# A change to a kernel

A Trainium2 kernel in raw Bass. Each change is traced through the code before it is run; then its result is given, and at the end why.

## The inputs

The reference program's inputs, by name, type and shape:

~~~text
x: float32 [8, 256, 256]
ctx_768: float32 [8, 77, 192]
L0_xattn_Wq: float32 [256, 256]
L0_xattn_bq: float32 [256]
L0_xattn_Wk: float32 [192, 256]
L0_xattn_bk: float32 [256]
L0_xattn_Wv: float32 [192, 256]
L0_xattn_bv: float32 [256]
L0_xattn_Wo: float32 [256, 256]
L0_xattn_bo: float32 [256]
L0_ffn_wr: float32 [256, 8]
L0_ffn_br: float32 [8]
L0_ffn_w1: float32 [8, 256, 1024]
L0_ffn_b1: float32 [8, 1024]
L0_ffn_w2: float32 [8, 1024, 256]
L0_ffn_b2: float32 [8, 256]
L1_xattn_Wq: float32 [256, 512]
L1_xattn_Wk: float32 [192, 512]
L1_xattn_Wv: float32 [192, 512]
L1_xattn_Wo: float32 [512, 256]
L1_xattn_bo: float32 [256]
L1_ffn_router_w: float32 [256, 8]
L1_ffn_w0_kernel: float32 [8, 256, 1368]
L1_ffn_w1_kernel: float32 [8, 256, 1368]
L1_ffn_wo_kernel: float32 [8, 1368, 256]
~~~

## The kernel

This version passes the check below. Parts that the changes do not touch are left out, as marked.

~~~python
from contextlib import ExitStack
import concourse.bass as bass
from concourse import mybir
F32 = mybir.dt.float32
F16 = mybir.dt.float16
U32 = mybir.dt.uint32
ALU = mybir.AluOpType
ACT = mybir.ActivationFunctionType
AX = mybir.AxisListType.X
P = 128
NB = 8
TPB = 2
NT = NB * TPB
D = 256
DC = D // P
CK = 77
CC = 192
CR = 96
E = 8
# ... lines 20 to 25 left out
SL = NB * CAP
ST = 256
SLT = NT * P // ST + E - 1
EPS = 1e-5
CLAMP = 10000.0
# ... lines 31 to 36 stand in the diff
C_ID, C_TRI, C_ONE, C_REV, C_ROW, C_J, C_K, C_TOK, C_HM0, C_HM1 = 0, 128, 256, 384, 512, 640, 768, 832, 848, 856
C_END = 858
V_BQ, V_BK, V_BV, V_BO0, V_BO1, V_BR, V_WR0, V_WR1 = 0, 2, 4, 260, 516, 772, 780, 796
V_END = 812
def build(nc, x, ctx_t, consts, vecs, b1c, b2w, wq0, wk0, wv0, wo0, wq1, wk1, wv1, wo1, f0w1, f0w2, f1w0, f1w1, f1wo, out):
    slots0 = nc.dram_tensor("slots0", (SLT * ST, D), F32, kind="Internal").ap()
    slots1 = nc.dram_tensor("slots1", (E * SL + 2 * NT * P, D), F32, kind="Internal").ap()
    y0 = nc.dram_tensor("y0_rows", (SLT * ST, D), F32, kind="Internal").ap()
    y1 = nc.dram_tensor("y1_rows", (E * SL, D), F32, kind="Internal").ap()
    ctx = ExitStack()
    with ctx:
        def sb(name, shape, dt=F32):
            return ctx.enter_context(nc.sbuf_tensor(name, shape, dt))
        sems = {}
        def sem(name):
            if name not in sems:
                sems[name] = ctx.enter_context(nc.semaphore(name))
            return sems[name]
        x_sb = sb("x_sb", [P, NT * D])
        cst = sb("cst", [P, C_END])
        vec = sb("vec", [P, V_END])
        aw = sb("aw", [P, 16 * D])
        xt = sb("xt", [P, 2, 2, DC * SL], F16)
        xns = sb("xns", [P, NT * D])
# ... lines 61 to 63 left out
        b2t = sb("b2t", [P, 2, D])
        texp = sb("texp", [P, NT], U32)
        si = sb("si", [P, 2, NT], U32)
        stage = sb("stage", [P, 2, FC1 * D])
        W1 = 2 * DC * F1 + FC1 * D
# ... lines 69 to 75 stand in the diff
        mv = sb("mv", [P, NT * 2])
        rstd = sb("rstd", [P, NT])
        y_sb = sb("y_sb", [P, 4 * D])
        hid = sb("hid", [P, 2, 4 * P])
# ... lines 80 to 85 stand in the diff
        lg = sb("lg", [P, NT * E])
        gt = sb("gt", [P, 12, NT * E])
        gs = sb("gs", [P, 12, NT])
        gi = sb("gi", [P, 2, NT], U32)
        ps = ctx.enter_context(nc.psum_tensor("ps", [P, 8, 512], F32))
        ident = cst[:, C_ID:C_ID + P]
        tri = cst[:, C_TRI:C_TRI + P]
        ones = cst[:, C_ONE:C_ONE + P]
        def xtile(t):
            return x_sb[:, bass.ds(t * D, D)] if not isinstance(t, int) else x_sb[:, t * D:(t + 1) * D]
        def cols(tensor, start, n):
            return tensor[:, bass.ds(start, n)] if not isinstance(start, int) else tensor[:, start:start + n]
        def free(eng, s, count):
            if not isinstance(count, int) or count > 0:
                eng.wait_ge(s, count)
        def three(eng, out_ap, a, b, first, last, shared=False):
            eng.matmul(out_ap, a[0], b[0], start=first, stop=False, skip_group_check=shared)
            eng.matmul(out_ap, a[0], b[1], start=False, stop=False, skip_group_check=shared)
            return eng.matmul(out_ap, a[1], b[0], start=False, stop=last, skip_group_check=shared)
        class Attention:
            def __init__(self, n, heads, dh, weights, mask_col, clip, bias):
# ... lines 107 to 117 left out
                self.hb = 4 if n else 16
                self.pvb = 2 if n else 6
                self.scale = float(dh) ** -0.5
                flat = arena[:, :, :, :].rearrange("p a b c -> p (a b c)").bitcast(F32)
                nk = NB * heads * CK
# ... lines 123 to 130 stand in the diff
                end = at + 2 * DC * i
                self.kf = [flat[:, end + c * NB * CK:end + (c + 1) * NB * CK] for c in range(2)]
                def pair(tensor, rows, start, k, n):
                    return [tensor[0:rows, start + s * k * n:start + (s + 1) * k * n].rearrange("p (k n) -> p k n", k=k)
# ... lines 135 to 144 left out
                self.splits = ((self.ctx_t, self.ctx_s, XS), (self.wk, self.wks, WS), (self.wv, self.wvs, WS),
                               (self.wq, self.wqs, WS), (self.wo, self.wos, WS))
            def s(self, name):
                return sem(f"att{self.n}_{name}")
        att = [
            Attention(0, 16, 16, (wk0, wv0, wq0, wo0), C_HM0, True, True),
# ... lines 151 to 170 stand in the diff
            eng.reciprocal(rstd[:, :], rstd[:, :]).then_inc(sem("ln_rs"), 1)
            eng.wait_ge(sem("ln_rs"), n + 1)
        def ln_stats_scalar(eng, n):
            eng.wait_ge(sem("ln_ve"), n + 1)
            eng.activation(rstd[:, :], rstd[:, :], ACT.Sqrt).then_inc(sem("ln_sq"), 1)
        def normalize(eng, dst, t):
            return eng.tensor_scalar(dst, xtile(t), cols(mv, t * 2, 1), cols(rstd, t, 1), ALU.subtract, ALU.mult)
        def att_loads(eng, a):
            eng.dma_start(a.ctx_t, ctx_t).then_inc(a.s("w"), 16)
            for dst, src in zip((a.wk, a.wv, a.wq, a.wo), a.weights):
# ... lines 181 to 188 stand in the diff
                    for k in range(2):
# ... lines 190 to 217 stand in the diff
            for c in range(a.nc):
                eng.wait_ge(a.s("k"), c + 1)
                if c >= 2:
                    eng.wait_ge(a.s("km"), (c - 1) * a.hpc)
                src = ps[:, 0:2, 0:NB * CK // 2]
                dst = a.kf[c % 2].rearrange("p (h n) -> p h n", h=2)
                if a.bias:
                    ins = eng.activation(dst, src, ACT.Identity, bias=bqk[:, 2 + c:3 + c], scale=QS / (WS * XS))
# ... lines 226 to 256 stand in the diff
            for t in range(NT):
                if t >= 2:
                    eng.wait_ge(a.s("xt"), t - 1)
                normalize(eng, xn[:, t % 2, :], t).then_inc(a.s("xn"), 1)
                eng.wait_ge(a.s("xn"), t + 1)
                eng.tensor_tensor(xtile(t), xtile(t), vec[:, vb:vb + D], ALU.add).then_inc(a.s("xb"), 1)
        AHEAD = 3
        def over_tiles(eng, parts):
            def step(i, u):
                for offset, part in parts:
                    v = u + offset
                    if not isinstance(i, int) or 0 <= 2 * i + v < NT:
                        part(i + v // 2, v % 2)
            for s in range(-AHEAD, 2):
                step(s // 2, s % 2)
            with eng.Fori(1, (NT - AHEAD) // 2) as i:
                step(i, 0)
                step(i, 1)
            for s in range((NT - AHEAD) // 2 * 2, NT + 1):
                step(s // 2, s % 2)
        def ahead(t, n):
            return min(t + n, NT) if isinstance(t, int) else t + n
        def att_tensor(eng, a):
            G = a.groups
            def turn_x(i, u):
                t = i * 2 + u
                eng.wait_ge(a.s("xn"), t + 1)
                for c in range(DC):
                    mm = eng.transpose(ps[:, 7, c * P:(c + 1) * P], xn[:, u, c * P:(c + 1) * P], ident)
# ... lines 286 to 291 stand in the diff
                        mm = three(eng, ps[:, 4, c * P:(c + 1) * P], [w[:, k, c * P:(c + 1) * P] for w in a.wqs],
                                   [xt[:, 0, s, k * P:(k + 1) * P] for s in range(2)], k == 0, k == DC - 1)
                mm.then_inc(a.s("q"), 1)
            def scores(i, u):
                t = i * 2 + u
# ... lines 297 to 303 stand in the diff
                        mm = three(eng, ps[:, m // a.ppb, m % a.ppb * a.w:(m % a.ppb + 1) * a.w],
# ... lines 305 to 314 stand in the diff
                        eng.wait_ge(a.s("pts"), t * G + (g - 1))
                    for j in range(4):
                        h = 4 * g + j
                        mm = eng.transpose(ps[0:CK, 6 + g % 2, j * P:(j + 1) * P], p_exp[:, h * CK:(h + 1) * CK], ident)
                    mm.then_inc(a.s("pt"), 1)
            def weighted(i, u):
# ... lines 321 to 332 stand in the diff
                eng.wait_ge(a.s("on"), t + 1)
                eng.wait_ge(a.s("ql"), ahead(t, 3))
                for c in range(a.nc):
                    mm = eng.transpose(ps[:, 4, c * P:(c + 1) * P], o_n[:, c * P:(c + 1) * P], ident)
                mm.then_inc(a.s("ot"), 1)
            def project(i, u):
                t = i * 2 + u
                eng.wait_ge(a.s("ol"), t + 1)
                free(eng, a.s("x"), t)
                for c in range(a.nc):
                    mm = three(eng, ps[:, 5, 0:D], [o[:, 1, c * P:(c + 1) * P] for o in (hh, hl)],
                               [w[:, c, :] for w in a.wos], c == 0, c == a.nc - 1)
# ... lines 345 to 354 stand in the diff
                eng.wait_ge(a.s("xh"), t + 1)
                free(eng, a.s("q"), t)
                eng.scalar_tensor_tensor(out=xt[:, 0, 1, 0:D], in0=ps[:, 7, 0:D], scalar=XS, in1=xt[:, 0, 0, 0:D],
                                         op0=ALU.mult, op1=ALU.subtract).then_inc(a.s("xl"), 1)
            def softmax(i, u):
# ... lines 360 to 390 stand in the diff
                free(eng, a.s("sc"), t)
                if a.bias:
                    ins = eng.tensor_tensor(hl[:, 0, 0:a.inner], qf[:, 0:a.inner], hh[:, 0, 0:a.inner], ALU.subtract)
                else:
                    ins = eng.scalar_tensor_tensor(out=hl[:, 0, 0:a.inner], in0=ps[:, 4, 0:a.inner], scalar=QS / (WS * XS),
                                                   in1=hh[:, 0, 0:a.inner], op0=ALU.mult, op1=ALU.subtract)
                ins.then_inc(a.s("ql"), 1)
            def average(i, u):
                t, nv = i * 2 + u, a.dh + 1
                eng.wait_ge(a.s("pv"), t + 1)
                free(eng, a.s("ot"), t)
                nb = H // a.hb
                pv = ps[:, a.pvb:a.pvb + nb, 0:a.hb * nv].rearrange("p k (h n) -> p k h n", n=nv)
                r3 = rec[:, 0:H].rearrange("p (k h) -> p k h", k=nb)
                dst = o_n[:, 0:a.inner].rearrange("p (k h n) -> p k h n", k=nb, n=a.dh)
                eng.reciprocal(r3, pv[:, :, :, a.dh]).then_inc(a.s("rec"), 1)
                eng.wait_ge(a.s("rec"), t + 1)
                for k in range(nb):
                    ins = eng.tensor_tensor(dst[:, k], pv[:, k, :, 0:a.dh],
                                            r3[:, k].unsqueeze(2).to_broadcast([P, a.hb, a.dh]), ALU.mult)
                ins.then_inc(a.s("on"), 1)
            def o_lo(i, u):
                t = i * 2 + u
                eng.wait_ge(a.s("oh"), t + 1)
# ... lines 415 to 434 stand in the diff
                if a.bias:
                    free(eng, a.s("ql"), t)
                    for c in range(a.nc):
                        ins = eng.activation(qf[:, c * P:(c + 1) * P], ps[:, 4, c * P:(c + 1) * P], ACT.Identity,
                                             bias=bqk[:, c:c + 1], scale=QS / (WS * XS))
                    ins.then_inc(a.s("qf"), 1)
                    eng.wait_ge(a.s("qf"), t + 1)
                free(eng, a.s("sc"), t)
                if a.bias:
                    ins = eng.activation(hh[:, 0, 0:a.inner], qf[:, 0:a.inner], ACT.Copy)
                else:
                    ins = eng.activation(hh[:, 0, 0:a.inner], ps[:, 4, 0:a.inner], ACT.Copy, scale=QS / (WS * XS))
# ... lines 447 to 462 stand in the diff
            for t in range(NT):
                normalize(eng, xns[:, t * D:(t + 1) * D], t).then_inc(sem("rt_xn"), 1)
            for t in range(NT):
                eng.wait_ge(sem("rt_l"), n * NT + t + 1)
                dst, src = lg[:, t * E:(t + 1) * E], ps[:, 6 + t % 2, 0:E]
                if n == 0:
                    ins = eng.tensor_tensor(dst, src, vec[:, V_BR:V_BR + E], ALU.add)
                else:
                    ins = eng.tensor_copy(dst, src)
                ins.then_inc(sem("rt_lb"), 1)
            eng.wait_ge(sem("rt_lb"), (n + 1) * NT)
        def route_tensor(eng, n):
            at = V_WR1 if n else V_WR0
            wr = vec[:, at:at + DC * E].rearrange("p (k e) -> p k e", k=DC)
# ... lines 477 to 505 stand in the diff
            return ap.unsqueeze(1).to_broadcast([P, NT, E])
        def g3(k):
            return gt[:, k, :].rearrange("p (t e) -> p t e", e=E)
        def c3(at):
# ... lines 510 to 512 left out
        class Chain:
            def __init__(self, eng, name):
                self.eng, self.sem, self.n = eng, sem(name), 0
            def __call__(self, ins):
                self.n += 1
                ins.then_inc(self.sem, 1)
# ... lines 519 to 525 left out
        def prefix(eng, ch, src, ping, pong, width, block):
            step = block
            while step < width:
                ch(eng.tensor_copy(ping[:, 0:step], src[:, 0:step]))
                ch(eng.tensor_tensor(ping[:, step:width], src[:, step:width], src[:, 0:width - step], ALU.add))
                src, ping, pong = ping, pong, ping
# ... lines 532 to 534 left out
        def gate0_vector(eng):
# ... lines 536 to 560 left out
            eng.sem_inc(sem("route0"), 1)
        def gate0_tensor(eng):
            eng.wait_ge(sem("oh0"), 1)
            eng.matmul(ps[:, 0, 0:NT * E], tri, gt[:, 1, :], start=True, stop=True)
            eng.matmul(ps[:, 1, 0:NT * E], ones, gt[:, 1, :], start=True, stop=True).then_inc(sem("rank"), 1)
        sem("gmax"), sem("gexp"), sem("oh1"), sem("p1"), sem("m1k"), sem("p2"), sem("route1")
        def gate1_vector(eng):
            ch = Chain(eng, "gate1")
            ch(eng.reduce_max(gs[:, 0, :], lg3, AX))
            eng.tensor_tensor(g3(0), lg3, bcast(gs[:, 0, :]), ALU.subtract).then_inc(sem("gmax"), 1)
# ... lines 571 to 578 left out
            eng.sem_inc(sem("oh1"), 1)
            def kept(bank, m, dst):
                for par in range(2):
                    src = ps[:, bank + par, 0:NB * E].rearrange("p (g e) -> p g e", e=E)
# ... lines 583 to 594 stand in the diff
                ch(eng.reduce_sum(gs[:, 4, :], g3(m), AX))
                ch(eng.tensor_scalar(gs[:, 6, :], gs[:, 4, :], -1.0, 1.0, ALU.mult, ALU.add))
                ch(eng.tensor_scalar(gs[:, 7, :], cst[:, C_TOK:C_TOK + NT], float(E * SL + c * NT * P), None, ALU.add))
                ch(eng.tensor_tensor(gs[:, 7, :], gs[:, 7, :], gs[:, 6, :], ALU.mult))
                ch(eng.tensor_tensor(gs[:, 7, :], gs[:, 7, :], gs[:, 5, :], ALU.add))
# ... lines 600 to 606 stand in the diff
            def o(b):
                return ps[:, b, 0:NB * E].rearrange("p (g e) -> p g e", e=E)
            eng.wait_ge(sem("oh1"), 1)
            eng.matmul(o(0), tri, view(3, 0), start=True, stop=True)
            eng.matmul(o(1), ones, view(3, 0), start=True, stop=False)
            eng.matmul(o(1), tri, view(3, 1), start=False, stop=True).then_inc(sem("p1"), 1)
            eng.wait_ge(sem("m1k"), 1)
# ... lines 614 to 619 left out
            eng.matmul(o(3), tri, view(4, 1), start=False, stop=True).then_inc(sem("p2"), 1)
        def gate1_scalar(eng):
            eng.wait_ge(sem("gmax"), 1)
            eng.activation(gt[:, 1, :], gt[:, 0, :], ACT.Exp).then_inc(sem("gexp"), 1)
        sem("zeros"), sem("zfill"), sem("scat0"), sem("scat1")
        for r in range(4):
            sem(f"back0_{r}"), sem(f"back1_{r}"), sem(f"back2_{r}")
# ... lines 627 to 635 stand in the diff
        def gather_pool(eng, which, rows, index, buf):
            for t in range(NT):
                eng.indirect_dma_start(out=buf[:, t * D:(t + 1) * D], out_offset=None, in_=rows,
                                       in_offset=bass.IndirectOffsetOnAxis(ap=index[:, t:t + 1], axis=0))\
# ... lines 640 to 648 left out
        def steps(eng, n, units, pairs, single, step):
# ... lines 650 to 657 left out
        U0 = FC0 // 2
# ... lines 659 to 711 left out
            def turn(j, landed, par):
                eng.wait_ge(sem(f"f0_dx{par}"), landed)
                free(eng, sem("f0_xlo"), j)
                for s in range(2):
                    for c in range(DC):
                        mm = eng.transpose(ps[:, 2, c * ST + s * P:c * ST + (s + 1) * P],
                                           xs[:, par, s * D + c * P:s * D + (c + 1) * P], ident)
                mm.then_inc(sem("f0_tr"), 1)
# ... lines 720 to 747 left out
                mm.then_inc(sem("f0_y"), 1)
# ... lines 749 to 755 left out
            eng.sem_inc(sem("f0_y"), 1)
# ... lines 757 to 780 left out
                free(eng, sem("f0_y"), u)
# ... lines 782 to 786 left out
                    free(eng, sem("f0_y"), j * U0 + 1 if not isinstance(j, int) or j else 0)
# ... lines 788 to 796 left out
        def ffn0_vector(eng):
# ... lines 798 to 807 left out
            def result(i, k):
                par = (k // U0 - 1) % 2
                u, j = i * (2 * U0) + (k - 1), i * 2 + (k // U0 - 1)
                eng.wait_ge(sem("f0_y"), u + 2)
                eng.wait_ge(sem("f0_out"), (j + 1) * 16)
                eng.wait_ge(sem(f"f0_db{par}"), i * 32 + 32 * ((k // U0 - 1) // 2 + 1))
                for s in range(2):
                    ins = eng.scalar_tensor_tensor(out=y_sb[:, (par * 2 + s) * D:(par * 2 + s + 1) * D],
                                                   in0=ps[:, 4 + 2 * par + s, 0:D], scalar=1.0 / (WS * HS0),
                                                   in1=b2t[:, par, :], op0=ALU.mult, op1=ALU.add)
                ins.then_inc(sem("f0_yx"), 1)
            def step(i, k):
# ... lines 820 to 822 left out
                eng.scalar_tensor_tensor(out=hl[:, k % 2, :], in0=hid[:, k % 2, :], scalar=HS0, in1=hh[:, k % 2, :],
                                         op0=ALU.mult, op1=ALU.subtract).then_inc(sem("f0_lo"), 1)
# ... lines 825 to 830 left out
            eng.sem_inc(sem("f0_lo"), 1)
            eng.sem_inc(sem("f0_yx"), 2)
            eng.sem_inc(sem("f0_out"), 32)
# ... lines 834 to 836 left out
            last = steps(eng, 0, U0, SLT // 2, True, step)
            result(last, 3 * U0)
        def ffn0_add(eng):
            for t in range(NT):
# ... lines 841 to 846 stand in the diff
        MAIN = (FC1 - 1) * D
        def ffn1_slice(f):
            if f < 8:
# ... lines 850 to 854 left out
        def ffn1_loads(eng):
            def piece(i, k):
                q, e = k % 3, i * 2 + k // 3
                src = (f1w0, f1w1, f1wo)[q]
                src = src[e:e + 1] if isinstance(e, int) else src[bass.ds(e, 1)]
# ... lines 860 to 863 left out
                if q < 2:
                    eng.dma_start(stage[:, k % 2, 0:DC * F1].rearrange("p (k n) -> p k n", n=F1),
                                  src.rearrange("e (k p) n -> p (e k) n", p=P)).then_inc(sem(f"f1_st{k % 2}"), 16)
# ... lines 867 to 878 left out
            def turn(e, landed):
                eng.wait_ge(sem("f1_dx"), landed)
                free(eng, sem("f1_xlo"), e)
                for c in range(DC):
                    for s in range(4):
                        mm = eng.transpose(ps[:, 6 + c, s * P:(s + 1) * P], xs4[:, s * D + c * P:s * D + (c + 1) * P], ident)
                mm.then_inc(sem("f1_tr"), 1)
# ... lines 886 to 994 left out
        def ffn1_vector(eng):
# ... lines 996 to 1007 left out
            def step(i, k):
# ... lines 1009 to 1022 left out
                eng.tensor_tensor(hl[0:m, k % 2, :], hid[0:m, k % 2, :], hh[0:m, k % 2, :],
                                  ALU.subtract).then_inc(sem("f1_lo"), 1)
            eng.sem_inc(sem("f1_m"), 1)
            eng.sem_inc(sem("f1_lo"), 1)
# ... lines 1027 to 1031 left out
        def ffn1_add(eng):
            for t in range(NT):
                if t % 4 == 0:
                    eng.wait_ge(sem(f"back1_{t // 4}"), 64)
                eng.scalar_tensor_tensor(out=xtile(t), in0=xns[:, t * D:(t + 1) * D], scalar=gs[:, 2, t:t + 1],
                                         in1=xtile(t), op0=ALU.mult, op1=ALU.add).then_inc(sem("add1"), 1)
# ... lines 1038 to 1040 left out
                eng.scalar_tensor_tensor(out=xtile(t), in0=back2[:, t * D:(t + 1) * D], scalar=gs[:, 3, t:t + 1],
                                         in1=xtile(t), op0=ALU.mult, op1=ALU.add).then_inc(sem("add2"), 1)
# ... lines 1043 to 1047 left out
                   .then_inc(sem("xout"), 16)
            eng.wait_ge(sem("xout"), 16 * (NT // 4))
        sem("load"), sem("xload"), sem("xout")
        block = ctx.enter_context(nc.Block())
# ... lines 1052 to 1063 stand in the diff
                sp.dma_start(rows.rearrange("(k p) n -> p k n", p=P), y_sb[:, 0:D].unsqueeze(1).to_broadcast([P, n, D]))\
                  .then_inc(sem("zfill"), 16)
            sp.wait_ge(att[0].s("wl"), 5)
            att_loads(sp, att[1])
            ffn0_loads(sp)
            sp.wait_ge(att[1].s("wl"), 5)
            ffn1_loads(sp)
            x_stores(sp)
            for name, count in (("f0_out", 16 * SLT + 32), ("f1_out", 16 * E + 16), ("scat0", 16 * NT), ("scat1", 32 * NT)):
                sp.wait_ge(sem(name), count)
        @block.gpsimd
        def _(pool):
# ... lines 1076 to 1085 stand in the diff
                    pool.wait_ge(sem("f0_out"), 16 * SLT + 32)
                    gather_pool(pool, 0, y0, gi[:, 0, :], xns)
            pool.wait_ge(sem("f1_out"), 16 * E + 16)
            gather_pool(pool, 1, y1, gi[:, 0, :], xns)
            gather_pool(pool, 2, y1, gi[:, 1, :], back2)
# ... lines 1091 to 1104 stand in the diff
            gate1_scalar(act)
# ... lines 1106 to 1124 stand in the diff
            ffn1_add(dve)
        @block.tensor
        def _(pe):
            pe.wait_ge(sem("load"), 32)
# ... lines 1129 to 1133 left out
            pe.wait_ge(sem("f0_yx"), SLT + 2)
# ... lines 1135 to 1139 left out
def kernel(**inputs):
# ... lines 1141 to 1146 left out
    def cols(v):
        return v.reshape(-1, P).T
# ... lines 1149 to 1152 left out
    consts = np.concatenate([
        p[:, None] == p[None, :],
        p[:, None] < p[None, :],
        np.ones((P, P)),
        wide((np.zeros((NT, 1)) + (E - e)).reshape(1, -1)),
        wide((e * SL + (t // TPB) * CAP).reshape(1, -1)),
# ... lines 1159 to 1164 left out
    vecs = np.ascontiguousarray(np.concatenate([
        cols(g["L0_xattn_bq"]), cols(g["L0_xattn_bk"]),
        wide(g["L0_xattn_bv"]), wide(g["L0_xattn_bo"]), wide(g["L1_xattn_bo"]), wide(g["L0_ffn_br"]),
        chunks(g["L0_ffn_wr"], P).reshape(P, -1), chunks(g["L1_ffn_router_w"], P).reshape(P, -1),
    ], axis=1))
# ... lines 1170 to 1189 left out
~~~

## The check

Each version is built for the chip and then run in the instruction-level simulator with its race detector on. The run must end, and the outputs must be finite and agree with the reference within bounds. A version can fail by a data race, a semaphore race, a deadlock, NaN or inf, wrong values, a read of memory that it has not written, or a refusal by the build. The simulator fills memory that was never written with NaN and refuses most reads of bytes that still belong to an earlier tile.

## Change 1, to the kernel above

~~~diff
--- before.py
+++ after.py
@@ -31,6 +31,8 @@
 WS = 128.0
 XS = 64.0
 QS = 4.0
+VS = 8.0
+PS = 1024.0
 OS = 8.0
 HS0 = 8.0
 HS1 = 1.0 / 32
@@ -69,7 +71,7 @@
         arena = sb("arena", [P, 2, 2, W1], F16)
         s_exp = sb("s_exp", [P, 16 * CK])
         p_exp = sb("p_exp", [P, 16 * CK])
-        xnt = sb("xnt", [P, 2, D])
+        xnt = sb("xnt", [P, 4, D])
         red = sb("red", [P, 16])
         rec = sb("rec", [P, 16])
         st6 = sb("st6", [P, NT, 6])
@@ -80,6 +82,7 @@
         hga = sb("hga", [P, 2, 4 * P])
         o_n, qf = hid[:, 0, :], hga[:, 0, :]
         xn = sb("xn", [P, 2, D])
+        bvs = sb("bvs", [1, D])
         bqk = sb("bqk", [P, 4])
         hh = sb("hh", [P, 2, 4 * P], F16)
         hl = sb("hl", [P, 2, 4 * P], F16)
@@ -123,8 +126,9 @@
                 nv = NB * heads * (dh + 1)
                 half = arena[:, :, :, :].rearrange("p a b c -> p (a b c)")
                 self.kms = [half[:, s * nk:(s + 1) * nk] for s in range(2)]
-                self.v = flat[0:CK, nk:nk + nv]
-                self.pt = flat[0:CK, nk + nv:nk + nv + heads * P]
+                self.vs = [half[0:CK, 2 * nk + s * nv:2 * nk + (s + 1) * nv] for s in range(2)]
+                at = 2 * (nk + nv)
+                self.pts = [half[0:CK, at + s * heads * P:at + (s + 1) * heads * P] for s in range(2)]
                 self.ctx_t = stage[0:CR, 0, 0:2 * NB * CK].rearrange("p (k n) -> p k n", k=2)
                 i = self.inner
                 at = nk + nv + heads * P
@@ -151,20 +155,22 @@
             Attention(1, 8, 64, (wk1, wv1, wq1, wo1), C_HM1, False, False),
         ]
         for a in att:
-            for name in ("w", "wh", "wl", "k", "kf", "kh", "km", "v", "vs", "ones", "xn", "xb", "xt", "xh", "xl", "q",
-                         "qh", "ql", "sc", "clip", "max", "p", "pt", "pts", "pv", "rec", "on", "ot", "oh", "ol",
-                         "pr", "x") + (("qf", "sub") if a.clip else ()):
+            for name in ("w", "wh", "wl", "k", "kf", "kh", "km", "v", "vh", "vs", "ones", "xn", "xb", "xt", "xh", "xl", "q",
+                         "qh", "ql", "sc", "max", "p", "pt", "ph", "pts", "pv", "rec", "on", "ot", "oh", "ol",
+                         "pr", "x") + (("qf", "sub", "neg") if a.clip else ("sub",)):
                 a.s(name)
         sem("bias")
         for name in ("st", "mv", "ve", "sq", "rs"):
             sem(f"ln_{name}")
-        def ln_stats_vector(eng, n, wait_x):
-            wait_x()
-            for t in range(NT):
-                eng.bn_stats(st6[:, t, :], xtile(t)).then_inc(sem("ln_st"), 1)
-            for t in range(NT):
-                eng.wait_ge(sem("ln_st"), n * NT + t + 1)
-                eng.bn_aggr(mv[:, 2 * t:2 * t + 2], st6[:, t, :]).then_inc(sem("ln_mv"), 1)
+        def ln_tile(eng, n, t, done):
+            eng.wait_ge(done, t + 1)
+            dst = st6[:, t:t + 1, :] if isinstance(t, int) else st6[:, bass.ds(t, 1), :]
+            eng.bn_stats(dst.rearrange("p a n -> p (a n)"), xtile(t)).then_inc(sem("ln_st"), 1)
+        def ln_aggregate(eng, n, t):
+            eng.wait_ge(sem("ln_st"), t + (n * NT + 1))
+            src = st6[:, t:t + 1, :] if isinstance(t, int) else st6[:, bass.ds(t, 1), :]
+            eng.bn_aggr(cols(mv, t * 2, 2), src.rearrange("p a n -> p (a n)")).then_inc(sem("ln_mv"), 1)
+        def ln_finish_vector(eng, n):
             eng.wait_ge(sem("ln_mv"), (n + 1) * NT)
             eng.tensor_scalar(rstd[:, :], mv[:, 1:2 * NT:2], EPS, None, ALU.add).then_inc(sem("ln_ve"), 1)
             eng.wait_ge(sem("ln_sq"), n + 1)
@@ -181,8 +187,7 @@
                 eng.dma_start(dst, src).then_inc(a.s("w"), 16)
         def att_kv_tensor(eng, a):
             half = NB * CK // 2
-            eng.wait_ge(a.s("wl"), 2)
-            for c in range(a.nc):
+            def keys(c):
                 if c:
                     eng.wait_ge(a.s("kf"), c)
                 for h in range(2):
@@ -190,28 +195,40 @@
                         mm = three(eng, ps[:, h, 0:half], [w[:, k, c * P:(c + 1) * P] for w in a.wks],
                                    [w[:, k, h * half:(h + 1) * half] for w in a.ctx_s], k == 0, k == 1)
                 mm.then_inc(a.s("k"), 1)
+            eng.wait_ge(a.s("wl"), 2)
+            keys(0)
+            keys(1)
             eng.wait_ge(a.s("wl"), 3)
+            if a.bias:
+                eng.wait_ge(sem("bias"), 1)
             for b in range(NB):
                 if b >= 2:
                     eng.wait_ge(a.s("vs"), b - 1)
+                dst = ps[0:CK, 2 + b % 2, 0:a.inner]
                 for k in range(2):
-                    mm = three(eng, ps[0:CK, 2 + b % 2, 0:a.inner], [w[:, k, b * CK:(b + 1) * CK] for w in a.ctx_s],
-                               [w[:, k, :] for w in a.wvs], k == 0, k == 1)
+                    mm = three(eng, dst, [w[:, k, b * CK:(b + 1) * CK] for w in a.ctx_s],
+                               [w[:, k, :] for w in a.wvs], k == 0, k == 1 and not a.bias)
+                if a.bias:
+                    mm = eng.matmul(dst, ones[0:1, 0:CK], bvs[0:1, :], start=False, stop=True)
                 mm.then_inc(a.s("v"), 1)
-        def values(eng, a, b):
-            eng.wait_ge(a.s("v"), b + 1)
-            dst = a.v.rearrange("p (b h n) -> p b h n", b=NB, h=a.H)[:, b, :, 0:a.dh]
-            src = ps[0:CK, 2 + b % 2, 0:a.inner].rearrange("p (h n) -> p h n", n=a.dh)
+            for c in range(2, a.nc):
+                keys(c)
+        def att_split_scalar(eng, a):
+            eng.wait_ge(a.s("w"), 80)
+            for src, dst, scale in a.splits:
+                eng.activation(dst[0], src, ACT.Copy, scale=scale).then_inc(a.s("wh"), 1)
+        def att_split_vector(eng, a):
             if a.bias:
-                bv = vec[0:CK, V_BV:V_BV + a.inner].rearrange("p (h n) -> p h n", n=a.dh)
-                ins = eng.scalar_tensor_tensor(out=dst, in0=src, scalar=1.0 / (WS * XS), in1=bv, op0=ALU.mult, op1=ALU.add)
-            else:
-                ins = eng.activation(dst, src, ACT.Copy, scale=1.0 / (WS * XS))
-            ins.then_inc(a.s("vs"), 1)
+                eng.tensor_scalar(bvs[:, :], vec[0:1, V_BV:V_BV + D], WS * XS, None, ALU.mult)
+                eng.tensor_scalar(bqk[:, :], vec[:, V_BQ:V_BQ + 4], QS, None, ALU.mult).then_inc(sem("bias"), 1)
+            for n, (src, dst, scale) in enumerate(a.splits):
+                eng.wait_ge(a.s("wh"), n + 1)
+                eng.scalar_tensor_tensor(out=dst[1], in0=src, scalar=scale, in1=dst[0], op0=ALU.mult,
+                                         op1=ALU.subtract).then_inc(a.s("wl"), 1)
+        def value_views(a, b):
+            dst = [v.rearrange("p (b h n) -> p b h n", b=NB, h=a.H)[:, b, :, 0:a.dh] for v in a.vs]
+            return dst, ps[0:CK, 2 + b % 2, 0:a.inner].rearrange("p (h n) -> p h n", n=a.dh)
         def att_kv_scalar(eng, a):
-            for n, (src, dst, scale) in enumerate(a.splits):
-                eng.wait_ge(a.s("w"), 80)
-                eng.activation(dst[0], src, ACT.Copy, scale=scale).then_inc(a.s("wh"), 1)
             kmh = a.kms[0].rearrange("p (b h n) -> p b h n", b=NB, h=a.H)
             if a.bias:
                 eng.wait_ge(sem("bias"), 1)
@@ -226,31 +243,30 @@
                 else:
                     ins = eng.activation(dst, src, ACT.Copy, scale=QS / (WS * XS))
                 ins.then_inc(a.s("kf"), 1)
+                if c == 1:
+                    for b in range(NB):
+                        dst, src = value_views(a, b)
+                        eng.wait_ge(a.s("v"), b + 1)
+                        eng.activation(dst[0], src, ACT.Copy, scale=VS / (WS * XS)).then_inc(a.s("vh"), 1)
                 eng.wait_ge(a.s("kf"), c + 1)
                 for j in range(a.hpc):
                     eng.activation(kmh[:, :, c * a.hpc + j, :], a.kf[c % 2].rearrange("p (b n) -> p b n", b=NB), ACT.Copy,
                                    scale=cst[:, a.mask_col + j:a.mask_col + j + 1]).then_inc(a.s("kh"), 1)
-            if not a.bias:
-                for b in range(NB):
-                    values(eng, a, b)
         def att_kv_vector(eng, a):
-            if a.bias:
-                eng.tensor_scalar(bqk[:, :], vec[:, V_BQ:V_BQ + 4], QS, None, ALU.mult).then_inc(sem("bias"), 1)
-            for n, (src, dst, scale) in enumerate(a.splits):
-                eng.wait_ge(a.s("wh"), n + 1)
-                eng.scalar_tensor_tensor(out=dst[1], in0=src, scalar=scale, in1=dst[0], op0=ALU.mult,
-                                         op1=ALU.subtract).then_inc(a.s("wl"), 1)
             kmh, kml = (k.rearrange("p (b h n) -> p b h n", b=NB, h=a.H) for k in a.kms)
             for c in range(a.nc):
+                if c == 1:
+                    for b in range(NB):
+                        dst, src = value_views(a, b)
+                        eng.wait_ge(a.s("vh"), b + 1)
+                        eng.scalar_tensor_tensor(out=dst[1], in0=src, scalar=VS / (WS * XS), in1=dst[0], op0=ALU.mult,
+                                                 op1=ALU.subtract).then_inc(a.s("vs"), 1)
                 for j in range(a.hpc):
                     h = c * a.hpc + j
                     eng.wait_ge(a.s("kh"), h + 1)
                     eng.scalar_tensor_tensor(out=kml[:, :, h, :], in0=a.kf[c % 2].rearrange("p (b n) -> p b n", b=NB),
                                              scalar=cst[:, a.mask_col + j:a.mask_col + j + 1], in1=kmh[:, :, h, :],
                                              op0=ALU.mult, op1=ALU.subtract).then_inc(a.s("km"), 1)
-            if a.bias:
-                for b in range(NB):
-                    values(eng, a, b)
         def att_prepare_pool(eng, a):
             vb = V_BO1 if a.n else V_BO0
             eng.wait_ge(sem("ln_rs"), 2 * a.n + 1)
@@ -286,6 +302,7 @@
                 mm.then_inc(a.s("xt"), 1)
             def queries(i, u):
                 t = i * 2 + u
+                free(eng, a.s("ol"), t - 2)
                 eng.wait_ge(a.s("xl"), t + 1)
                 for c in range(a.nc):
                     for k in range(DC):
@@ -297,7 +314,7 @@
                 if isinstance(t, int) and t == 0:
                     eng.wait_ge(a.s("km"), a.H)
                 eng.wait_ge(a.s("ql"), t + 1)
-                free(eng, a.s("clip"), t)
+                free(eng, a.s("sub"), t)
                 for c in range(a.nc):
                     for h in range(a.per):
                         m = c * a.per + h
@@ -305,10 +322,16 @@
                                    [q[:, 0, c * P:(c + 1) * P] for q in (hh, hl)],
                                    [cols(k, i * (a.H * CK) + m * a.w, a.w) for k in a.kms], True, True)
                 mm.then_inc(a.s("sc"), 1)
-            def turn_p(i, u):
-                t = i * 2 + u
-                eng.wait_ge(a.s("p"), t + 1)
-                for g in range(G):
+            def turn_p_first(i, u):
+                turn_p(i, u, range(2))
+            def turn_p_rest(i, u):
+                turn_p(i, u, range(2, G))
+            def turn_p(i, u, groups):
+                t = i * 2 + u
+                for g in groups:
+                    if g == 0:
+                        eng.wait_ge(a.s("p"), t + 1)
+                        free(eng, a.s("on"), t)
                     if g == 1:
                         eng.wait_ge(a.s("xl"), ahead(t, AHEAD))
                     if g >= 2:
@@ -321,12 +344,12 @@
                 t, nv = i * 2 + u, a.dh + 1
                 if isinstance(t, int) and t == 0:
                     eng.wait_ge(a.s("vs"), NB)
-                    eng.wait_ge(a.s("ones"), 1)
+                    eng.wait_ge(a.s("ones"), 2)
                 eng.wait_ge(a.s("pts"), t * G + G)
                 for h in range(a.H):
-                    mm = eng.matmul(ps[:, a.pvb + h // a.hb, (h % a.hb) * nv:(h % a.hb + 1) * nv],
-                                    a.pt[:, h * P:(h + 1) * P], cols(a.v, i * (a.H * nv) + h * nv, nv),
-                                    start=True, stop=True)
+                    mm = three(eng, ps[:, a.pvb + h // a.hb, (h % a.hb) * nv:(h % a.hb + 1) * nv],
+                               [p[:, h * P:(h + 1) * P] for p in a.pts],
+                               [cols(v, i * (a.H * nv) + h * nv, nv) for v in a.vs], True, True)
                 mm.then_inc(a.s("pv"), 1)
             def turn_o(i, u):
                 t = i * 2 + u
@@ -345,10 +368,10 @@
                 mm.then_inc(a.s("pr"), 1)
             eng.wait_ge(a.s("wl"), len(a.splits))
             eng.wait_ge(a.s("vs"), NB)
-            over_tiles(eng, ((1, scores), (-1, project), (0, turn_p), (2, queries), (0, weighted), (3, turn_x), (0, turn_o)))
+            over_tiles(eng, ((0, turn_p_first), (-1, turn_o), (2, queries), (-1, project), (0, turn_p_rest), (2, scores),
+                             (0, weighted), (3, turn_x)))
         def att_vector(eng, a):
             H = a.H
-            s3 = s_exp[:, 0:H * CK].rearrange("p (h n) -> p h n", n=CK)
             lim = CLAMP / a.scale * QS * QS
             def x_lo(i, u):
                 t = i * 2 + u
@@ -360,31 +383,43 @@
                 t = i * 2 + u
                 eng.wait_ge(a.s("sc"), t + 1)
                 free(eng, a.s("p"), t)
+                hpb = H // a.banks
+                s4 = ps[:, 0:a.banks, 0:hpb * CK].rearrange("p k (h n) -> p k h n", n=CK)
+                sx = s_exp[:, 0:H * CK].rearrange("p (k h n) -> p k h n", k=a.banks, n=CK)
+                r4 = red[:, 0:H].rearrange("p (k h) -> p k h", k=a.banks)
+                eng.reduce_max(r4, s4, AX).then_inc(a.s("max"), 1)
+                steps = 2 if a.clip else 1
+                eng.wait_ge(a.s("max"), t * steps + 1)
                 if a.clip:
-                    eng.tensor_scalar(s_exp[:, 0:H * CK].rearrange("p (k n) -> p k n", k=a.banks),
-                                      ps[:, 0:a.banks, 0:a.w], lim, -lim, ALU.min, ALU.max).then_inc(a.s("clip"), 1)
-                    eng.wait_ge(a.s("clip"), t + 1)
-                    eng.reduce_max(red[:, 0:H], s3, AX).then_inc(a.s("max"), 1)
-                    eng.wait_ge(a.s("max"), t + 1)
-                    eng.tensor_tensor(s3, s3, red[:, 0:H].unsqueeze(2).to_broadcast([P, H, CK]),
-                                      ALU.subtract).then_inc(a.s("sub"), 1)
-                else:
-                    hpb = H // a.banks
-                    s4 = ps[:, 0:a.banks, 0:hpb * CK].rearrange("p k (h n) -> p k h n", n=CK)
-                    sx = s_exp[:, 0:H * CK].rearrange("p (k h n) -> p k h n", k=a.banks, n=CK)
-                    r4 = red[:, 0:H].rearrange("p (k h) -> p k h", k=a.banks)
-                    eng.reduce_max(r4, s4, AX).then_inc(a.s("max"), 1)
-                    eng.wait_ge(a.s("max"), t + 1)
-                    for k in range(a.banks):
-                        ins = eng.tensor_tensor(sx[:, k], s4[:, k], r4[:, k].unsqueeze(2).to_broadcast([P, hpb, CK]),
-                                                ALU.subtract)
-                    ins.then_inc(a.s("clip"), 1)
+                    eng.tensor_scalar(red[:, 0:H], red[:, 0:H], lim, -lim, ALU.min, ALU.max).then_inc(a.s("max"), 1)
+                    eng.wait_ge(a.s("max"), t * 2 + 2)
+                for k in range(a.banks):
+                    m = r4[:, k].unsqueeze(2).to_broadcast([P, hpb, CK])
+                    if a.clip:
+                        ins = eng.scalar_tensor_tensor(out=sx[:, k], in0=s4[:, k], scalar=-lim, in1=m, op0=ALU.max,
+                                                       op1=ALU.subtract)
+                    else:
+                        ins = eng.tensor_tensor(sx[:, k], s4[:, k], m, ALU.subtract)
+                ins.then_inc(a.s("sub"), 1)
+            def p_lo_first(i, u):
+                p_lo(i, u, range(2))
+            def p_lo_rest(i, u):
+                p_lo(i, u, range(2, a.groups))
+            def p_lo(i, u, groups):
+                t = i * 2 + u
+                for g in groups:
+                    eng.wait_ge(a.s("ph"), t * a.groups + (g + 1))
+                    cut = slice(g * 4 * P, (g + 1) * 4 * P)
+                    eng.scalar_tensor_tensor(out=a.pts[1][:, cut], in0=ps[0:CK, 6 + g % 2, :], scalar=PS,
+                                             in1=a.pts[0][:, cut], op0=ALU.mult, op1=ALU.subtract).then_inc(a.s("pts"), 1)
             def add(i, u):
                 t = i * 2 + u
                 eng.wait_ge(a.s("pr"), t + 1)
                 eng.wait_ge(a.s("xb"), t + 1)
                 eng.scalar_tensor_tensor(out=xtile(t), in0=ps[:, 5, 0:D], scalar=1.0 / (WS * OS), in1=xtile(t),
                                          op0=ALU.mult, op1=ALU.add).then_inc(a.s("x"), 1)
+            def stats(i, u):
+                ln_tile(eng, 2 * a.n + 1, i * 2 + u, a.s("x"))
             def q_lo(i, u):
                 t = i * 2 + u
                 eng.wait_ge(a.s("qh"), t + 1)
@@ -415,20 +450,27 @@
                 free(eng, a.s("pr"), t)
                 eng.scalar_tensor_tensor(out=hl[:, 1, 0:a.inner], in0=ps[:, 4, 0:a.inner], scalar=OS,
                                          in1=hh[:, 1, 0:a.inner], op0=ALU.mult, op1=ALU.subtract).then_inc(a.s("ol"), 1)
-            over_tiles(eng, ((2, x_lo), (1, softmax), (-1, add), (2, q_lo), (0, average), (0, o_lo)))
+            over_tiles(eng, ((1, softmax), (-1, o_lo), (0, p_lo_first), (2, q_lo), (0, p_lo_rest), (-1, add),
+                             (0, average), (-1, stats), (3, x_lo)))
+            for t in range(NT):
+                ln_aggregate(eng, 2 * a.n + 1, t)
         def att_scalar(eng, a):
             def x_hi(i, u):
                 t = i * 2 + u
                 eng.wait_ge(a.s("xt"), t + 1)
                 free(eng, a.s("q"), t)
                 eng.activation(xt[:, 0, 0, 0:D], ps[:, 7, 0:D], ACT.Copy, scale=XS).then_inc(a.s("xh"), 1)
-            def turned(i, u):
-                t = i * 2 + u
-                for g in range(a.groups):
+            def p_hi_first(i, u):
+                p_hi(i, u, range(2))
+            def p_hi_rest(i, u):
+                p_hi(i, u, range(2, a.groups))
+            def p_hi(i, u, groups):
+                t = i * 2 + u
+                for g in groups:
                     eng.wait_ge(a.s("pt"), t * a.groups + (g + 1))
                     free(eng, a.s("pv"), t)
-                    eng.activation(a.pt[:, g * 4 * P:(g + 1) * 4 * P], ps[0:CK, 6 + g % 2, :], ACT.Copy)\
-                       .then_inc(a.s("pts"), 1)
+                    eng.activation(a.pts[0][:, g * 4 * P:(g + 1) * 4 * P], ps[0:CK, 6 + g % 2, :], ACT.Copy, scale=PS)\
+                       .then_inc(a.s("ph"), 1)
             def q_hi(i, u):
                 t = i * 2 + u
                 eng.wait_ge(a.s("q"), t + 1)
@@ -447,16 +489,21 @@
                 ins.then_inc(a.s("qh"), 1)
             def exponential(i, u):
                 t = i * 2 + u
-                eng.wait_ge(a.s("sub" if a.clip else "clip"), t + 1)
+                eng.wait_ge(a.s("sub"), t + 1)
                 free(eng, a.s("pt"), t * a.groups)
-                eng.activation(p_exp[:, 0:a.H * CK], s_exp[:, 0:a.H * CK], ACT.Exp, scale=a.scale / (QS * QS))\
-                   .then_inc(a.s("p"), 1)
+                if a.clip:
+                    eng.activation(p_exp[:, 0:a.H * CK], s_exp[:, 0:a.H * CK], ACT.Relu, scale=-1.0).then_inc(a.s("neg"), 1)
+                    eng.wait_ge(a.s("neg"), t + 1)
+                    ins = eng.activation(p_exp[:, 0:a.H * CK], p_exp[:, 0:a.H * CK], ACT.Exp, scale=-a.scale / (QS * QS))
+                else:
+                    ins = eng.activation(p_exp[:, 0:a.H * CK], s_exp[:, 0:a.H * CK], ACT.Exp, scale=a.scale / (QS * QS))
+                ins.then_inc(a.s("p"), 1)
             def o_hi(i, u):
                 t = i * 2 + u
                 eng.wait_ge(a.s("ot"), t + 1)
                 free(eng, a.s("pr"), t)
                 eng.activation(hh[:, 1, 0:a.inner], ps[:, 4, 0:a.inner], ACT.Copy, scale=OS).then_inc(a.s("oh"), 1)
-            over_tiles(eng, ((2, x_hi), (0, turned), (2, q_hi), (1, exponential), (0, o_hi)))
+            over_tiles(eng, ((0, p_hi_first), (-1, o_hi), (2, q_hi), (0, p_hi_rest), (1, exponential), (3, x_hi)))
         for name in ("xn", "t", "xf", "l", "lb"):
             sem(f"rt_{name}")
         def route_vector(eng, n):
@@ -477,29 +524,30 @@
             eng.wait_ge(att[n].s("x"), NT)
             def turn(t):
                 eng.wait_ge(sem("rt_xn"), n * NT + t + 1)
-                if t >= 2:
-                    eng.wait_ge(sem("rt_xf"), n * NT + t - 1)
+                if t >= 4:
+                    eng.wait_ge(sem("rt_xf"), n * NT + t - 3)
                 for c in range(DC):
-                    mm = eng.transpose(ps[:, 4 + t % 2, c * P:(c + 1) * P], xns[:, t * D + c * P:t * D + (c + 1) * P],
+                    mm = eng.transpose(ps[:, t % 4, c * P:(c + 1) * P], xns[:, t * D + c * P:t * D + (c + 1) * P],
                                        ident)
                 mm.then_inc(sem("rt_t"), 1)
-            turn(0)
+            for t in range(3):
+                turn(t)
             for t in range(NT):
-                if t + 1 < NT:
-                    turn(t + 1)
+                if t + 3 < NT:
+                    turn(t + 3)
                 eng.wait_ge(sem("rt_xf"), n * NT + t + 1)
                 if t >= 2:
                     eng.wait_ge(sem("rt_lb"), n * NT + t - 1)
                 for c in range(DC):
-                    mm = eng.matmul(ps[:, 6 + t % 2, 0:E], xnt[:, t % 2, c * P:(c + 1) * P], wr[:, c, :],
+                    mm = eng.matmul(ps[:, 6 + t % 2, 0:E], xnt[:, t % 4, c * P:(c + 1) * P], wr[:, c, :],
                                     start=(c == 0), stop=(c == DC - 1))
                 mm.then_inc(sem("rt_l"), 1)
         def route_scalar(eng, n):
             for t in range(NT):
                 eng.wait_ge(sem("rt_t"), n * NT + t + 1)
-                if t >= 2:
-                    eng.wait_ge(sem("rt_l"), n * NT + t - 1)
-                eng.activation(xnt[:, t % 2, :], ps[:, 4 + t % 2, 0:D], ACT.Copy).then_inc(sem("rt_xf"), 1)
+                if t >= 4:
+                    eng.wait_ge(sem("rt_l"), n * NT + t - 3)
+                eng.activation(xnt[:, t % 4, :], ps[:, t % 4, 0:D], ACT.Copy).then_inc(sem("rt_xf"), 1)
         def bcast(ap):
             return ap.unsqueeze(2).to_broadcast([P, NT, E])
         def over_t(ap):
@@ -583,12 +631,7 @@
                     ch(eng.tensor_copy(gt[:, dst, :].rearrange("p (g u e) -> p g u e", u=2, e=E)[:, :, par, :], src))
                 ch(eng.tensor_scalar(gt[:, 0, :], gt[:, dst, :], float(CAP), None, ALU.is_lt))
                 ch(eng.tensor_tensor(gt[:, m, :], gt[:, m, :], gt[:, 0, :], ALU.mult))
-            eng.wait_ge(sem("p1"), 1)
-            kept(0, 3, 5)
-            eng.sem_inc(sem("m1k"), 1)
-            eng.wait_ge(sem("p2"), 1)
-            kept(2, 4, 6)
-            for c, (m, pos) in enumerate(((3, 5), (4, 6))):
+            def place(c, m, pos):
                 ch(eng.tensor_tensor(g3(0), g3(pos), row3, ALU.add))
                 ch(eng.tensor_tensor(g3(0), g3(0), g3(m), ALU.mult))
                 ch(eng.reduce_sum(gs[:, 5, :], g3(0), AX))
@@ -600,7 +643,14 @@
                 ch(eng.tensor_copy(si[:, c, :], gs[:, 7, :]))
                 ch(eng.tensor_copy(gi[:, c, :], gs[:, 5, :]))
                 ch(eng.tensor_tensor(gs[:, 2 + c, :], gs[:, 2 + c, :], gs[:, 4, :], ALU.mult))
-            eng.sem_inc(sem("route1"), 1)
+                eng.sem_inc(sem("route1"), 1)
+            eng.wait_ge(sem("p1"), 1)
+            kept(0, 3, 5)
+            eng.sem_inc(sem("m1k"), 1)
+            place(0, 3, 5)
+            eng.wait_ge(sem("p2"), 1)
+            kept(2, 4, 6)
+            place(1, 4, 6)
         def gate1_tensor(eng):
             def view(k, par):
                 return gt[:, k, :].rearrange("p (g u e) -> p g u e", u=2, e=E)[:, :, par, :]
@@ -627,9 +677,9 @@
         sem("add1"), sem("add2"), sem("add0")
         def scatter_pool(eng, n):
             eng.wait_ge(sem("zfill"), 32)
-            eng.wait_ge(sem(f"route{n}"), 1)
-            for t in range(NT):
-                for c in range(n + 1):
+            for c in range(n + 1):
+                eng.wait_ge(sem(f"route{n}"), c + 1)
+                for t in range(NT):
                     idx = si[:, c, t:t + 1] if n else gi[:, c, t:t + 1]
                     eng.indirect_dma_start(out=(slots0, slots1)[n], out_offset=bass.IndirectOffsetOnAxis(ap=idx, axis=0),
                                            in_=xns[:, t * D:(t + 1) * D], in_offset=None).then_inc(sem(f"scat{n}"), 16)
@@ -841,6 +891,11 @@
                 if t % 4 == 0:
                     eng.wait_ge(sem(f"back0_{t // 4}"), 64)
                 eng.tensor_tensor(xtile(t), xtile(t), xns[:, t * D:(t + 1) * D], ALU.add).then_inc(sem("add0"), 1)
+                if t:
+                    ln_tile(eng, 2, t - 1, sem("add0"))
+            ln_tile(eng, 2, NT - 1, sem("add0"))
+            for t in range(NT):
+                ln_aggregate(eng, 2, t)
         U1 = FC1
         PIECE = [(0, DC * F1), (DC * F1, DC * F1), (2 * DC * F1, FC1 * D)]
         DONE = [4, 8, 11]
@@ -1052,12 +1107,12 @@
         @block.sync
         def _(sp):
             xv = x.rearrange("b (u p) n -> p (b u) n", p=P)
+            sp.dma_start(cst[:, :], consts).then_inc(sem("load"), 16)
+            sp.dma_start(vec[:, :], vecs).then_inc(sem("load"), 16)
+            att_loads(sp, att[0])
             for t in range(0, NT, 4):
                 sp.dma_start(x_sb[:, t * D:(t + 4) * D].rearrange("p (t n) -> p t n", n=D), xv[:, t:t + 4, :])\
                   .then_inc(sem("xload"), 16)
-            sp.dma_start(cst[:, :], consts).then_inc(sem("load"), 16)
-            sp.dma_start(vec[:, :], vecs).then_inc(sem("load"), 16)
-            att_loads(sp, att[0])
             sp.wait_ge(sem("zeros"), 1)
             for rows in (slots0, slots1[0:E * SL, :]):
                 n = rows.shape[0] // P
@@ -1076,10 +1131,11 @@
             pool.memset(y_sb[:, 0:D], 0.0).then_inc(sem("zeros"), 1)
             for n in range(2):
                 a = att[n]
-                v = a.v.rearrange("p (b h n) -> p b h n", b=NB, h=a.H)
                 if n:
                     pool.wait_ge(sem("f0_y"), SLT * U0 + 1)
-                pool.memset(v[:, :, :, a.dh], 1.0).then_inc(a.s("ones"), 1)
+                for v, one in zip(a.vs, (VS, 0.0)):
+                    v = v.rearrange("p (b h n) -> p b h n", b=NB, h=a.H)
+                    pool.memset(v[:, :, :, a.dh], one).then_inc(a.s("ones"), 1)
                 att_prepare_pool(pool, a)
                 scatter_pool(pool, n)
                 if n == 0:
@@ -1091,14 +1147,17 @@
         @block.scalar
         def _(act):
             act.wait_ge(sem("load"), 32)
+            att_split_scalar(act, att[0])
             ln_stats_scalar(act, 0)
             att_kv_scalar(act, att[0])
             att_scalar(act, att[0])
             ln_stats_scalar(act, 1)
             route_scalar(act, 0)
             ffn0_scalar(act)
+            act.wait_ge(sem("f0_y"), SLT * U0 + 1)
+            att_split_scalar(act, att[1])
+            att_kv_scalar(act, att[1])
             ln_stats_scalar(act, 2)
-            att_kv_scalar(act, att[1])
             att_scalar(act, att[1])
             ln_stats_scalar(act, 3)
             route_scalar(act, 1)
@@ -1106,19 +1165,26 @@
             ffn1_scalar(act)
         @block.vector
         def _(dve):
-            ln_stats_vector(dve, 0, lambda: dve.wait_ge(sem("xload"), 16 * (NT // 4)))
             dve.wait_ge(sem("load"), 32)
+            att_split_vector(dve, att[0])
+            dve.wait_ge(sem("xload"), 16 * (NT // 4))
+            for t in range(NT):
+                dve.bn_stats(st6[:, t, :], xtile(t)).then_inc(sem("ln_st"), 1)
+            for t in range(NT):
+                ln_aggregate(dve, 0, t)
+            ln_finish_vector(dve, 0)
             att_kv_vector(dve, att[0])
             att_vector(dve, att[0])
-            ln_stats_vector(dve, 1, lambda: dve.wait_ge(att[0].s("x"), NT))
+            ln_finish_vector(dve, 1)
             route_vector(dve, 0)
             gate0_vector(dve)
             ffn0_vector(dve)
+            att_split_vector(dve, att[1])
+            att_kv_vector(dve, att[1])
             ffn0_add(dve)
-            ln_stats_vector(dve, 2, lambda: dve.wait_ge(sem("add0"), NT))
-            att_kv_vector(dve, att[1])
+            ln_finish_vector(dve, 2)
             att_vector(dve, att[1])
-            ln_stats_vector(dve, 3, lambda: dve.wait_ge(att[1].s("x"), NT))
+            ln_finish_vector(dve, 3)
             route_vector(dve, 1)
             gate1_vector(dve)
             ffn1_vector(dve)
~~~

### Trace

1. Hunks in order.
   - New constants `VS`, `PS`. `xnt` grows to 4 slots; `bvs` [1, D] is new.
   - `vs` and `pts` become fp16 pairs in `arena`. Semaphores `vh`, `ph`, `neg` arrive and `clip` goes.
   - LN statistics split into tile, aggregate and finish parts.
   - Key/value work is reordered over banks 0-3, with a K=1 bias matmul.
   - `queries` waits on `ol`; `scores` waits on `sub`; `turn_p` is split and waits on `on`; `weighted` uses `three`.
   - Softmax clips after the max. All three `over_tiles` lists are reordered.
   - Routing uses banks 0-3. Gate 1 runs `place` per choice, and the scatter loops over c outside t.
   - `ffn0_add` takes statistics. The x load moves later; attention 1's split and keys/values move before `ffn0_add`.

2. Do the pairs overlap other arena parts? `kms` fills fp16 0..2nk. `vs` fills 2nk..2nk+2nv. `pts` starts at 2(nk+nv) and takes 2·heads·128. The end in fp32 words is nk+nv+heads·P, exactly the later `at = nk + nv + heads * P`. They are disjoint, with the old footprint.

3. Who writes the new bytes? Column dh comes from `zip(a.vs, (VS, 0.0))`, two increments, matched by `ones` >= 2. Columns 0..dh come from scalar (`vh`) and vector (`vs`). The ratio holds: numerator PS·VS·p·v, denominator PS·VS·p. Peak p·1024 fits fp16.

4. Bias: `bvs` is written just before `bqk`, whose increment is `bias`; both are on the in-order vector queue. The tensor engine waits `bias` >= 1. The product is [1,77] by [1,256], both fp32, added into the open group with `stop=True`. `bvs` carries WS·XS·bv, and evacuation multiplies by VS/(WS·XS), so v+bv is scaled by 8. Correct.

5. Key/value deadlock, attention 1 (nc=4, hpc=2)? The tensor engine runs keys 0, then keys 1 after `kf` 1, then values, where b=2 needs `vs` 1. Scalar does c=0, then at c=1 writes kf and all value highs. Vector does km of chunk 0 and then the value lows. b=7 needs `vs` 6; keys(2) then needs `kf` 2, already given. Scalar at c=2 wants `km` 2, from chunk 0. No cycle. Bank 2 takes b=2 only after value 0's low part, which follows its high part, so scalar and vector never share a bank there.

6. Order of a middle step s.
   - Tensor: turn_p_first(s), turn_o(s-1), queries(s+2), project(s-1), turn_p_rest(s), scores(s+2), weighted(s), turn_x(s+3).
   - Vector: softmax(s+1), o_lo(s-1), p_lo_first(s), q_lo(s+2), p_lo_rest(s), add(s-1), average(s), stats(s-1), x_lo(s+3).
   - Scalar: p_hi_first(s), o_hi(s-1), q_hi(s+2), p_hi_rest(s), exponential(s+1), x_hi(s+3).

7. Does it stall? turn_p_first needs `p` s+1, `on` s and `xl` s+3, all from step s-1. turn_o needs `ql` s+2, also s-1. queries needs `ol` s: o_lo(s-1), preceded on vector only by softmax(s+1), which needs `sc` s+2 and `p` s+1 from step s-1. turn_p_rest needs `pts` from p_lo_first(s), which precedes q_lo. scores(s+2) needs `sub` s+2 (softmax, first on vector) and `ql` s+3. weighted needs p_lo_rest. Nothing points forward.

8. Edges: s=-3 runs turn_x(0), x_hi(0), x_lo(0). At s=-2, queries(0) waits `xl` 1 and only then turn_x(1) rewrites bank 7. At s=-1, scores(1) waits `sub` 1, vector's first action there. At s=0, queries(2) has t-2=0 and no wait, but scores(1) had waited `ql` 2, so bank 4 was read. The loop covers s=2..11, reaching tile 14; s=16 does turn_o(15), project(15), with waits capped at 16.

9. Bank conflicts? The PSUM page of the Trainium skill makes same-bank, same-quadrant access by two engines an error, so banks 4, 6, 7 and attention 1's pv banks 2 and 3 are checked.
   - Bank 4: turn_o(s-1) follows `ql` s+2, and queries(s+2) follows `ol` s.
   - Bank 6 in attention 0 also holds pv. weighted(s) follows all of `pts`, and the next turn_p g=0 waits `on`, so average has read it.
   - Bank 7: g=1 waits `xl`; turn_x follows weighted's `pts` wait.
   - g=2 waits `pts` t·G+1, after both p_hi and p_lo of g=0.
   - Attention 1's pv banks 2 and 3 are guarded by the same `on`.

10. Softmax values: m = clamp(max). sx = max(s,-lim) - m, then Relu(-sx), then Exp with negative scale. That gives exp(min(max(s,-lim),m)-m), the former clamp. `max` counts 2t+1 and 2t+2 agree with `steps = 2`. `neg` t+1 orders the in-place Exp, and `pt` t·G protects `p_exp` from the Relu. The vector operations have one PSUM input and one SBUF input each, which is legal.

11. LN counters: attention 0 is n=1, `ffn0_add` n=2, attention 1 n=3, after n=0. `ln_st` totals run 16, 32, 48, 64, and aggregate waits n·16+t+1. `ln_tile(eng, 2, t - 1, ...)` waits `add0` t. `mv` is rewritten only after the loop, when `x` 16 has passed through every pool normalize.

12. Routing: turn(4) reuses bank 0 after `rt_xf` 1, and scalar reuses `xnt` slot 0 at t=4 after `rt_l` 1. Entry waits on `x` NT, after softmax and average. Logits keep banks 6 and 7. The gate's banks 0 and 1 come after `oh0`, which follows all logits.

13. Gate 1: place(0) writes gt 0, gs 2, 4-7, si 0 and gi 0. Does it clash with the second rank matmuls, started by `m1k`? Those printed use `view(4, 1)`; gt 3 and 4 are not written by place. Lines 614-619 are left out. The first scatter reads only `si[:, 0]`, while place(1) writes `si[:, 1]`. `route1` reaches 2 and the scatter waits c+1.

14. Early split of attention 1: does it overwrite FFN 0 weights? Scalar waits `f0_y` SLT·U0+1, the same total pool uses before its arena memset, so matmul reads are finished. `result` waits `f0_y` u+2, which fits one initial increment. Lines 135-144 hiding some split destinations are left out. Vector is past its own `result`; the tensor engine still waits `f0_yx` SLT+2. ffn0_add feeds only `ln_finish_vector(dve, 2)`, and scalar reaches `ln_stats_scalar(act, 2)` after its keys, in matching order, so there is no cycle.

15. Leftovers: `clip`, `s3`, `a.v`, `a.pt` and `ln_stats_vector` have no remaining printed use. Space grows 3 KiB per partition (`xnt` 2, `bvs` 1); the total cannot be formed.

16. Weighing: no printed line gives a failure. The riskiest new access is attention 1's early split writing the arena beside the FFN 0 tail, closed by `act.wait_ge(sem("f0_y"), SLT * U0 + 1)`; next is bank 6, closed by `free(eng, a.s("on"), t)`. Remaining doubt is in the unseen destinations and the space total. A pass is expected.

Verdict before the run: it passes the check (chance of passing: 83 in 100).

### Result

The version passed the check.

## Why change 1 passed

A near version failed with a semaphore race:

~~~text
SemaphoreRace: DVE (I-2165) waits for semaphore $247 xload >= 16, which can be met by SP (I-59) (incremented it to 16) and also by SP (I-62) (incremented it to 64): on hardware the wait may pass after either.
~~~

From that version to this one:

~~~diff
--- before.py
+++ after.py
@@ -1168,7 +1168,6 @@
             dve.wait_ge(sem("load"), 32)
             att_split_vector(dve, att[0])
+            dve.wait_ge(sem("xload"), 16 * (NT // 4))
             for t in range(NT):
-                if t % 4 == 0:
-                    dve.wait_ge(sem("xload"), 4 * t + 16)
                 dve.bn_stats(st6[:, t, :], xtile(t)).then_inc(sem("ln_st"), 1)
             for t in range(NT):
~~~

The place most easily broken is the start of layer-norm statistics. The diff deletes `ln_stats_vector(dve, 0, lambda: ...)` and writes its wait out again on the vector queue, while the sync queue now issues the x loads after `att_loads(sp, att[0])`.

With NT = 16 there are four x loads, each adding 16 to the one semaphore `xload`, so it ends at 64. The version kept `dve.wait_ge(sem("xload"), 16 * (NT // 4))`, that is 64. Only all four loads together reach 64, so every tile has landed before the first `bn_stats`.

The near version replaced it with `if t % 4 == 0: dve.wait_ge(sem("xload"), 4 * t + 16)`, giving 16, 32, 48 and 64. The message names the first, `xload >= 16`: it can be met by I-59 or by I-62, so reaching 16 does not show that the first four tiles arrived.

The deciding rule is in the message. The Trainium skill's DMA page agrees: a DMA's completion arrives as separate engine increments, so with two DMAs in flight on one semaphore an intermediate count can be filled by the later one, and stale reads were observed on trn2. Harm on a chip from the near version is therefore likely, but not run.

The trace in hindsight. The pass was forecast without closing the risk that the near run exposes. Step 1 lists "The x load moves later", and no later step counts `xload`. Step 11 counts `ln_st` as 16, 32, 48, 64 but leaves open when the x tiles that `bn_stats` reads have landed.

The last sentence of step 10 is too broad: `reduce_max` reads PSUM alone and the clamp of `red` reads SBUF alone, and only the subtractions have one input of each, so the operations are still legal. Steps 5, 7 and 9 work through the key/value, pipeline-order and bank questions. Steps 13 and 14 touch left-out lines, and step 15 leaves the space total open. The pass settles those doubts for the check: the build fits, and no overlap or race was reported.

To carry over. When a wait on a semaphore shared by several DMAs in flight is rewritten or made finer, count all their increments: only the full total shows that a particular load has landed, unless each load has its own semaphore, or the increments left out of the count are ordered after the wait or after the increments that it counts.
